# A change to a kernel

A Trainium2 kernel in Tile for eight cores. Each change is traced through the code before it is run; then its result is given, and at the end why.

## The inputs

From the reference program:

~~~python
kernel_name = 'mk_metaformer_d1_conv_nhwc256_r2_303303'
~~~

The reference program's inputs, by name, type and shape, before any split over the cores:

~~~text
x: bfloat16 [1, 64, 128, 128]
L0_conv_ln_w: bfloat16 [64, 128, 128]
L0_conv_ln_b: bfloat16 [64, 128, 128]
L0_conv_wq: bfloat16 [128, 64]
L0_conv_wk: bfloat16 [128, 64]
L0_conv_wv: bfloat16 [128, 64]
L0_conv_wb: bfloat16 [4, 64]
L0_conv_wg_w: bfloat16 [128, 64]
L0_conv_wg_b: bfloat16 [128]
L0_conv_wrep_w: bfloat16 [64, 128]
L0_conv_wrep_b: bfloat16 [64]
L0_ffn_Wg: bfloat16 [128, 8]
L0_ffn_bg: bfloat16 [8]
L0_ffn_W1: bfloat16 [8, 128, 512]
L0_ffn_b1: bfloat16 [8, 512]
L0_ffn_W2: bfloat16 [8, 512, 128]
L0_ffn_b2: bfloat16 [8, 128]
~~~

## The kernel

This version passes the check below.

~~~python
from contextlib import ExitStack
import concourse.bass as bass
import concourse.tile as tile
from concourse import mybir
from concourse.libnrt import PhysicalAddress, get_dma_mask_from_physical, logical_to_physical_core_id
from concourse.masks import make_identity
F32 = mybir.dt.float32
BF16 = mybir.dt.bfloat16
AF = mybir.ActivationFunctionType
ALU = mybir.AluOpType
AX = mybir.AxisListType
GROUPS = [list(range(8))]
NODE = 128
PSUM = bass.MemoryType.PSUM
def input_shard_spec():
    every = ("core_a", "core_b", "hbm")
    return {
        "x": (None, None, every, None),
        "L0_conv_ln_w": (None, every, None),
        "L0_conv_ln_b": (None, every, None),
    }
def kernel(tc, ins, outs):
    nc = tc.nc
    out = outs[0]
    V, S, T, G = nc.vector, nc.scalar, nc.tensor, nc.gpsimd
    def w(name):
        return ins["L0_" + name]
    with ExitStack() as es:
        const = es.enter_context(tc.tile_pool(name="const", bufs=1))
        work = es.enter_context(tc.tile_pool(name="work", bufs=2))
        psA = es.enter_context(tc.tile_pool(name="psA", bufs=3, space=PSUM))
        psB = es.enter_context(tc.tile_pool(name="psB", bufs=2, space=PSUM))
        def bankA(shape, dt, name):
            return psA.tile(shape, dt, name=name, tag="a")
        def bankB(shape, dt, name):
            return psB.tile(shape, dt, name=name, tag="b")
        PE, ACT, DVE = mybir.EngineType.PE, mybir.EngineType.Activation, mybir.EngineType.DVE
        es.enter_context(tc.manual_schedule(engines={PE}))
        ones = const.tile([128, 512], BF16, name="ones")
        V.memset(ones[:], 1.0)
        xs = const.tile([128, 8, 128], BF16, name="xs")
        lw = const.tile([128, 8, 128], BF16, name="lw")
        lb = const.tile([128, 8, 128], BF16, name="lb")
        for dst, src in ((xs, ins["x"][0]), (lw, w("conv_ln_w")), (lb, w("conv_ln_b"))):
            for ih in range(2):
                (nc.sync, nc.scalar)[ih].dma_start(out=dst[64 * ih:64 * ih + 64], in_=src[:, 8 * ih:8 * ih + 8, :])
            if dst is xs:
                S.preload_act_table_set("natural_log_exp_and_others")
        wn = const.tile([128, 4, 2, 64], BF16, name="wn")
        wb_n = const.tile([4, 2, 64], BF16, name="wb_n")
        wrep_n = const.tile([64, 128], BF16, name="wrep_n")
        gbr = const.tile([128, 128], BF16, name="gbr")
        rb16 = const.tile([128, 1], BF16, name="rb16")
        b1n = const.tile([32, 128], BF16, name="b1n")
        b2 = const.tile([8, 128], BF16, name="b2")
        Wg = const.tile([128, 8], BF16, name="Wg")
        bg = const.tile([1, 8], BF16, name="bg")
        W1 = const.tile([128, 8, 512], BF16, name="W1")
        W2 = const.tile([128, 8, 4, 128], BF16, name="W2")
        ident = const.tile([128, 128], BF16, name="ident")
        make_identity(nc, ident[:])
        V.memset(gbr[:], 0.0)
        for n, k in enumerate(("wv", "wg_w", "wq", "wk")):
            G.dma_start(out=wn[:, n], in_=w("conv_" + k)[:, :].unsqueeze(1).broadcast_to([128, 2, 64]))
        G.dma_start(out=wb_n[:], in_=w("conv_wb")[:, :].unsqueeze(1).broadcast_to([4, 2, 64]))
        for ih in range(2):
            nc.sync.dma_start(out=gbr[64 * ih:64 * ih + 1, :], in_=w("conv_wg_b")[:].unsqueeze(0))
        for ih in range(2):
            nc.sync.dma_start(out=rb16[64 * ih:64 * ih + 64], in_=w("conv_wrep_b")[:].unsqueeze(1))
        nc.sync.dma_start(out=wrep_n[:], in_=w("conv_wrep_w")[:, :])
        nc.sync.dma_start(out=Wg[:], in_=w("ffn_Wg")[:, :])
        nc.sync.dma_start(out=bg[:], in_=w("ffn_bg")[:].unsqueeze(0))
        nc.sync.dma_start(out=b1n[:], in_=w("ffn_b1")[:, :].rearrange("e (c p) -> (e c) p", p=128))
        nc.sync.dma_start(out=b2[:], in_=w("ffn_b2")[:, :])
        onesf = const.tile([128, 128], F32, name="onesf")
        V.memset(onesf[:], 1.0)
        eps1 = const.tile([128, 1], F32, name="eps1")
        V.memset(eps1[:], 1e-6)
        eps2 = const.tile([128, 1], F32, name="eps2")
        V.memset(eps2[:], 1e-5)
        VT = const.tile([128, 16, 4, 33], BF16, name="VT")
        V.memset(VT[:, :, :, 32:33], 1.0)
        nms = const.tile([128, 8, 2, 32], BF16, name="nms")
        V.memset(nms[:], 0.0)
        sel4 = const.tile([128, 4], BF16, name="sel4")
        V.tensor_add(sel4[:], ident[:, 0:4], ident[:, 32:36])
        V.tensor_add(sel4[:], sel4[:], ident[:, 64:68])
        V.tensor_add(sel4[:], sel4[:], ident[:, 96:100])
        sel = const.tile([128, 4, 128], BF16, name="sel")
        V.tensor_copy(sel[:], sel4[:].unsqueeze(2).broadcast_to([128, 4, 128]))
        dum = bankB([128, 512], F32, "dum")
        def busy(n):
            for _ in range(n):
                T.matmul(dum[:], lhsT=ones[:, 0:128], rhs=ones[:], start=True, stop=True)
        def stats(src, name):
            n = src.shape[1]
            st = work.tile([128, n, 6], F32, name=name + "st")
            mv = work.tile([128, n, 2], F32, name=name + "mv")
            for il in range(n):
                V.bn_stats(out=st[:, il, :], in_=src[:, il, :])
            for il in range(n):
                V.bn_aggr(out=mv[:, il, :], in_=st[:, il, :])
            return mv
        mv = stats(xs, "c")
        ln = work.tile([128, 8], F32, name="ln")
        ve = work.tile([128, 8], F32, name="ve")
        rs = work.tile([128, 8], F32, name="rs")
        S.activation(ln[:], mv[:, :, 1], AF.Ln, bias=eps1[:])
        S.activation(rs[:], ln[:], AF.Exp, scale=-0.5)
        y2b = work.tile([128, 8], F32, name="y2b")
        y2s = work.tile([128, 1], F32, name="y2s")
        V.tensor_scalar_add(ve[:], mv[:, :, 1], 1e-6)
        V.reciprocal(ve[:], ve[:])
        V.scalar_tensor_tensor(out=y2b[:], in0=ve[:], scalar=1.0, in1=mv[:, :, 1], op0=ALU.mult, op1=ALU.mult, accum_out=y2s[:])
        busy(13)
        pv = bankA([16, 1], F32, "pv")
        T.matmul(pv[:], lhsT=onesf[:, 0:16], rhs=y2s[:], start=True, stop=True)
        vmsg = work.tile([16, 1], F32, name="vmsg")
        V.tensor_copy(vmsg[:], pv[:])
        vall = work.tile([128, 1], F32, name="vall")
        bmsg = const.tile([16, 512], BF16, name="bmsg")
        Ball = const.tile([128, 512], BF16, name="Ball")
        BTall = const.tile([128, 8, 64], BF16, name="BTall")
        yw = const.tile([128, 8, 128], BF16, name="yw")
        nmr = work.tile([128, 8], F32, name="nmr")
        V.scalar_tensor_tensor(out=nmr[:], in0=mv[:, :, 0], scalar=-1.0, in1=rs[:], op0=ALU.mult, op1=ALU.mult)
        for il in range(8):
            if il % 3 == 2:
                S.activation(yw[:, il, :], xs[:, il, :], AF.Identity, scale=rs[:, il:il + 1], bias=nmr[:, il:il + 1])
            else:
                V.tensor_scalar(out=yw[:, il, :], in0=xs[:, il, :], scalar1=mv[:, il, 0:1],
                                scalar2=rs[:, il:il + 1], op0=ALU.subtract, op1=ALU.mult)
        for ic in range(2):
            V.tensor_mul(yw[:, 4 * ic:4 * ic + 4], yw[:, 4 * ic:4 * ic + 4], lw[:, 4 * ic:4 * ic + 4])
        wT = const.tile([128, 4, 128], BF16, name="wT")
        busy(3)
        pT = bankB([128, 4, 128], BF16, "pT")
        for n in range(4):
            T.transpose(pT[:, n, :], wn[:, n, :, :].rearrange("o t c -> o (t c)"), ident[:])
        S.copy(wT[:, 0:2], pT[:, 0:2])
        S.mul(wT[:, 2], pT[:, 2], float(32 ** -0.5))
        S.copy(wT[:, 3], pT[:, 3])
        wbT = const.tile([128, 4], BF16, name="wbT")
        pB = bankA([128, 4], BF16, "pB")
        T.transpose(pB[:], wb_n[:].rearrange("o t c -> o (t c)"), ident[0:4, 0:4])
        S.copy(wbT[:], pB[:])
        xn = const.tile([128, 8, 128], BF16, name="xn")
        BT = const.tile([128, 4, 16], BF16, name="BT")
        rg = const.tile([128, 1], F32, name="rg")
        QK = const.tile([128, 2, 16, 128], BF16, name="QK")
        Q, K = QK[:, 0], QK[:, 1]
        th = const.tile([128, 16, 128], BF16, name="th")
        def qkv(cs, eng):
            ps = {}
            for c in cs:
                ps[c] = bankA([128, 2, 512], F32, "pqk")
            for n in range(2):
                for c in cs:
                    ih, ic = divmod(c, 2)
                    p = slice(64 * ih, 64 * ih + 64)
                    T.matmul(ps[c][:, n], lhsT=wT[p, 2 + n, :], rhs=xn[p, 4 * ic:4 * ic + 4, :].rearrange("p a b -> p (a b)"),
                             start=True, stop=True)
            for c in cs:
                eng(QK[:, :, 4 * c:4 * c + 4, :].rearrange("p n a b -> p n (a b)"), ps[c][:])
        def gmm(dst, ih, ic):
            p = slice(64 * ih, 64 * ih + 64)
            T.matmul(dst, lhsT=ones[p, 0:128], rhs=gbr[p, :].unsqueeze(1).broadcast_to([64, 4, 128]),
                     start=True, stop=False, skip_group_check=True)
        def vgmm(dst, n, ih, ic, a):
            p = slice(64 * ih, 64 * ih + 64)
            T.matmul(dst[:, a, :], lhsT=xn[p, 4 * ic + a, :], rhs=wT[p, n, :], start=(n == 0), stop=(a == 3 or n == 0),
                     skip_group_check=True)
        def gates0():
            pgg = bankA([128, 2, 4, 128], F32, "pgg")
            for ih in range(2):
                gmm(pgg[:, ih], ih, 0)
            for a in range(4):
                for ih in range(2):
                    vgmm(pgg[:, ih], 1, ih, 0, a)
            rows = th[:].rearrange("p (t u a) c -> p t u a c", t=2, u=2)[:, :, 0]
            S.activation(rows, pgg[:], AF.Tanh, scale=0.5)
        def values0():
            pvv = bankA([128, 2, 4, 128], F32, "pvv")
            for a in range(4):
                for ih in range(2):
                    vgmm(pvv[:, ih], 0, ih, 0, a)
            for ih in range(2):
                V.tensor_copy(VT[:, 8 * ih:8 * ih + 4, :, 0:32], pvv[:, ih].rearrange("p a (h c) -> p a h c", h=4))
        def gates1(ih):
            pgg = bankB([128, 4, 128], F32, "pgg")
            gmm(pgg[:], ih, 1)
            for a in range(4):
                vgmm(pgg, 1, ih, 1, a)
            S.activation(th[:, 8 * ih + 4:8 * ih + 8], pgg[:], AF.Tanh, scale=0.5)
            V.tensor_scalar_add(th[:, 8 * ih + 4:8 * ih + 8], th[:, 8 * ih + 4:8 * ih + 8], 1.0)
        def values1(ih):
            pvv = bankB([128, 4, 128], F32, "pvv")
            for a in range(4):
                vgmm(pvv, 0, ih, 1, a)
            S.copy(VT[:, 8 * ih + 4:8 * ih + 8, :, 0:32], pvv[:].rearrange("p a (h c) -> p a h c", h=4))
        with tc.collective(replica_groups=GROUPS, shared_outs=[vall[:], Ball[:], BTall[:]], sems=3) as cc:
            inc = cc.remote_dma_broadcast_einops(vall[:], vmsg[:], remote_sem=cc.sems[0], repeat="R p f -> S (R p) f")
            cc.wait_inc(cc.sems[0], inc, acquire=[vall[:]])
            with tc.manual_schedule(engines={PE, ACT, DVE}):
                pg = bankA([128, 1], F32, "pg")
                T.matmul(pg[:], lhsT=onesf[:], rhs=vall[:], start=True, stop=True)
                S.activation(rg[:], pg[:], AF.Ln, scale=1.0 / (16 * 8192), bias=eps2[:])
                S.activation(rg[:], rg[:], AF.Exp, scale=-0.5)
                S.preload_act_table_set("exp_and_others")
                busy(4)
                pbt0 = bankA([128, 2, 512], F32, "pbt0")
                def half(ic):
                    sl = slice(4 * ic, 4 * ic + 4)
                    V.scalar_tensor_tensor(out=xn[:, sl], in0=yw[:, sl], scalar=rg[:], in1=lb[:, sl], op0=ALU.mult, op1=ALU.add)
                    for il in range(4 * ic, 4 * ic + 4):
                        for ih in range(2):
                            p = slice(64 * ih, 64 * ih + 64)
                            T.matmul(pbt0[:, ih, 4 * il:4 * il + 4], lhsT=xn[p, il, :], rhs=wbT[p, :], start=True, stop=True)
                half(0)
                qkv((0, 2), S.copy)
                half(1)
                V.tensor_copy(BT[:].rearrange("p h (t i) -> p t i h", t=2),
                              pbt0[:, :, 0:32].rearrange("p t (i h) -> p t i h", h=4))
                inc2 = cc.remote_dma_broadcast_einops(BTall[:], BT[:].rearrange("p h i -> p (h i)"), remote_sem=cc.sems[1],
                                                      repeat="R p f -> S p R f")
                pbm = bankB([16, 512], BF16, "pbm")
                for h in range(4):
                    T.transpose(pbm[:, 128 * h:128 * h + 128], BT[:, h, :], ident[:])
                last_bmsg = V.tensor_copy(bmsg[:], pbm[:])
                inc = cc.remote_dma_broadcast_einops(Ball[:], bmsg[:], remote_sem=cc.sems[2], repeat="R p f -> S (R p) f")
                qkv((1,), V.tensor_copy)
                gates0()
                qkv((3,), S.copy)
                values0()
            cc.wait_inc(cc.sems[1], inc2, acquire=[BTall[:]])
            cc.wait_inc(cc.sems[2], inc, acquire=[Ball[:]])
        for e in range(0, 8, 2):
            for dst, src in ((W1, w("ffn_W1")[e:e + 2].rearrange("e d h -> d e h")),
                             (W2, w("ffn_W2")[e:e + 2].rearrange("e (c p) d -> p e c d", p=128))):
                d = nc.sync.dma_start(out=dst[:, e:e + 2], in_=src)
                tc.add_manual_dep(d.ins, last_bmsg.ins.name,
                                  mybir.DependencyInfo(mybir.DependencyClass.Sync, mybir.DependencyReason.DATA), reason="queue")
        wrepT = const.tile([128, 64], BF16, name="wrepT")
        wrep_p = const.tile([64, 4, 32], BF16, name="wrep_p")
        G.tensor_copy(wrep_p[:], wrep_n[:].rearrange("o (c h) -> o h c", h=4))
        pW = bankB([128, 64], BF16, "pW")
        T.transpose(pW[:], wrep_p[:].rearrange("o h c -> o (h c)"), ident[0:64, 0:64])
        S.mul(wrepT[:], pW[:], 0.5)
        pb1 = bankB([128, 32], BF16, "pb1")
        T.transpose(pb1[:], b1n[:], ident[0:32, 0:32])
        b1T = const.tile([128, 32], F32, name="b1T")
        S.copy(b1T[:], pb1[:])
        rb = const.tile([128, 1], F32, name="rb")
        G.tensor_copy(rb[:], rb16[:])
        bg4 = const.tile([1, 4, 8], BF16, name="bg4")
        G.tensor_copy(bg4[:], bg[:].unsqueeze(1).broadcast_to([1, 4, 8]))
        t_all = const.tile([128, 8, 128], F32, name="t_all")
        tnT = const.tile([128, 8, 128], BF16, name="tnT")
        wd = const.tile([128, 8, 8], F32, name="wd")
        order = (0, 2, 1, 3)
        def bias(b, h):
            if b is Ball:
                return b[:, 128 * h:128 * h + 128].unsqueeze(1).broadcast_to([128, 4, 128])
            return b[:, :, 16 * h:16 * h + 16].unsqueeze(1).broadcast_to([128, 4, 8, 16])
        def hrow(u, z):
            h = 2 * (u % 2) + z
            return h, slice(32 * h, 32 * h + 32)
        s1t, s2t, PTt, ot_, o_ = {}, {}, {}, {}, {}
        def qk(u1, u2):
            if u1 < 8:
                s1t[u1] = bankA([128, 2, 4, 128], F32, "s1")
            if u2 >= 0:
                s2t[u2] = bankA([128, 2, 4, 128], F32, "s2")
            for a in range(4):
                for u, st, L, R in ((u1, s1t, Q, K), (u2, s2t, K, Q)):
                    if 0 <= u < 8:
                        for z in range(2):
                            h, hp = hrow(u, z)
                            i = 4 * order[u // 2] + a
                            T.matmul(st[u][:, z, a, :], lhsT=L[hp, i, :], rhs=R[hp, i, :], start=(a == 0), stop=False,
                                     tile_position=(32 * h, 0), skip_group_check=True)
        def mx(u):
            for z in range(2):
                T.matmul(s1t[u][:, z], lhsT=ident[:], rhs=bias(Ball, hrow(u, z)[0]), start=False, stop=True, skip_group_check=True)
            V.tensor_reduce(out=nms[:, u, :, 0:4], in_=s1t[u][:], axis=AX.X, op=ALU.max, negate=True)
        def ex(u):
            pm = bankB([64, 128], BF16, "pm")
            T.transpose(pm[:], nms[:, u].rearrange("p h i -> p (h i)"), ident[:])
            lo = 64 * (u % 2)
            nmT = work.tile([128, 128], BF16, name="nmT")
            S.copy(nmT[lo:lo + 64], pm[:])
            for z in range(2):
                T.matmul(s2t[u][:, z], lhsT=ident[:], rhs=bias(BTall, hrow(u, z)[0]), start=False, stop=False, skip_group_check=True)
            for a in range(4):
                for z in range(2):
                    h, hp = hrow(u, z)
                    T.matmul(s2t[u][:, z, a, :], lhsT=sel[hp, a, :], rhs=nmT[hp, :], start=False, stop=True,
                             tile_position=(32 * h, 0), skip_group_check=True)
            PTt[u] = work.tile([128, 2, 4, 128], BF16, name="PT")
            S.activation(PTt[u][:], s2t[u][:], AF.Exp)
        def pvm(u):
            g = order[u // 2]
            po = bankB([128, 4, 2, 33], F32, "po")
            for a in range(4):
                for z in range(2):
                    T.matmul(po[:, a, z, :], lhsT=PTt[u][:, z, a, :], rhs=VT[:, 4 * g + a, hrow(u, z)[0], :], start=True, stop=True)
            rz = work.tile([128, 4, 2], F32, name="rz")
            V.reciprocal(rz[:], po[:, :, :, 32])
            o1 = work.tile([128, 4, 2, 32], BF16, name="o1")
            V.tensor_tensor(out=o1[:], in0=po[:, :, :, 0:32], in1=rz[:].unsqueeze(3).broadcast_to([128, 4, 2, 32]), op=ALU.mult)
            if u % 2 == 0:
                o_[g] = work.tile([128, 4, 4, 32], BF16, name="o")
            hs = slice(2 * (u % 2), 2 * (u % 2) + 2)
            G.tensor_tensor(out=o_[g][:, :, hs, :], in0=o1[:],
                            in1=th[:, 4 * g:4 * g + 4, :].rearrange("p a (h c) -> p a h c", h=4)[:, :, hs, :], op=ALU.mult)
        def otr(g):
            pt = bankB([128, 4, 128], BF16, "pt")
            for a in range(4):
                T.transpose(pt[:, a, :], o_[g][:, a].rearrange("p h c -> p (h c)"), ident[:])
            ot_[g] = work.tile([128, 4, 128], BF16, name="ot", bufs=3)
            S.copy(ot_[g][:], pt[:])
        def wrep(ic):
            pr = bankB([128, 4, 128], F32, "pr")
            for ih in range(2):
                T.matmul(pr[64 * ih:64 * ih + 64], lhsT=wrepT[:], rhs=ot_[2 * ih + ic][:], start=True, stop=True,
                         tile_position=(0, 64 * ih))
            V.scalar_tensor_tensor(out=t_all[:, 4 * ic:4 * ic + 4, :], in0=pr[:], scalar=rb[:],
                                   in1=xs[:, 4 * ic:4 * ic + 4, :], op0=ALU.add, op1=ALU.add)
        def rstd_pool(mv):
            v = work.tile([128, 4], F32, name="nv")
            y = work.tile([128, 4], F32, name="ny")
            z = work.tile([128, 4], F32, name="nz")
            i32 = mybir.dt.int32
            V.tensor_scalar_add(v[:], mv[:, :, 1], 1e-5)
            V.tensor_scalar(out=z[:].bitcast(i32), in0=v[:].bitcast(i32), scalar1=1, scalar2=None, op0=ALU.logical_shift_right)
            V.tensor_scalar(out=y[:].bitcast(i32), in0=z[:].bitcast(i32), scalar1=-1, scalar2=0x5F3759DF, op0=ALU.mult, op1=ALU.add)
            for _ in range(2):
                G.tensor_mul(z[:], y[:], y[:])
                G.tensor_mul(z[:], z[:], v[:])
                G.tensor_scalar(out=z[:], in0=z[:], scalar1=-0.5, scalar2=1.5, op0=ALU.mult, op1=ALU.add)
                G.tensor_mul(y[:], y[:], z[:])
            return y
        def norm(ic, mv, rs):
            tn = work.tile([128, 4, 128], BF16, name="tn")
            for il in range(4):
                V.tensor_scalar(out=tn[:, il, :], in0=t_all[:, 4 * ic + il, :], scalar1=mv[:, il, 0:1],
                                scalar2=rs[:, il:il + 1], op0=ALU.subtract, op1=ALU.mult)
            return tn
        def tokens(ic, tn, eng):
            pt = bankB([128, 4, 128], BF16, "ptn")
            for il in range(4):
                T.transpose(pt[:, il, :], tn[:, il, :], ident[:])
            eng(tnT[:, 4 * ic:4 * ic + 4], pt[:])
        def gate(ic):
            sl = slice(4 * ic, 4 * ic + 4)
            pl = bankB([128, 4, 8], F32, "pl")
            T.matmul(pl[:], lhsT=ones[0:1, 0:128], rhs=bg4[:], start=True, stop=False, skip_group_check=True)
            for il in range(4):
                T.matmul(pl[:, il, :], lhsT=tnT[:, 4 * ic + il, :], rhs=Wg[:], start=False, stop=(il == 3), skip_group_check=True)
            lg = work.tile([128, 4, 8], F32, name="lg")
            V.tensor_copy(lg[:], pl[:])
            mx8 = work.tile([128, 4, 8], F32, name="mx8")
            for il in range(4):
                V.max(out=mx8[:, il, :], in_=lg[:, il, :])
            ms = work.tile([128, 4], F32, name="ms")
            V.tensor_add(ms[:], mx8[:, :, 0], mx8[:, :, 1])
            dl = work.tile([128, 4, 8], F32, name="dl")
            V.scalar_tensor_tensor(out=dl[:], in0=ms[:].unsqueeze(2).broadcast_to([128, 4, 8]), scalar=-0.5, in1=lg[:],
                                   op0=ALU.mult, op1=ALU.add)
            S.activation(dl[:], dl[:], AF.Tanh)
            mk = work.tile([128, 4, 8], F32, name="mk")
            V.tensor_tensor(out=mk[:], in0=lg[:], in1=mx8[:, :, 1:2].broadcast_to([128, 4, 8]), op=ALU.is_ge)
            V.tensor_scalar(out=dl[:], in0=dl[:], scalar1=0.5, scalar2=0.5, op0=ALU.mult, op1=ALU.add)
            V.tensor_mul(wd[:, sl], dl[:], mk[:])
            wdb = work.tile([128, 4, 8], BF16, name="wdb")
            V.tensor_copy(wdb[:], wd[:, sl])
            return wdb
        def wdt(wdb):
            pw = bankB([8, 4, 128], BF16, "pw")
            for il in range(4):
                T.transpose(pw[:, il, :], wdb[:, il, :], ident[:])
            wdT = work.tile([8, 4, 128], BF16, name="wdT")
            V.tensor_copy(wdT[:], pw[:])
            return wdT
        def addb2(ic, wdT):
            tsl = t_all[:, 4 * ic:4 * ic + 4, :]
            p2 = bankB([128, 4, 128], F32, "p2")
            for il in range(4):
                T.matmul(p2[:, il, :], lhsT=wdT[:, il, :], rhs=b2[:], start=True, stop=True)
            V.tensor_add(tsl, tsl, p2[:])
        res = const.tile([128, 8, 128], BF16, name="res")
        left = [8] * 8
        class Unit:
            def __init__(self, e, lo, n):
                self.e, self.lo, self.n, self.hs, self.py = e, lo, n, [], None
            def up(self, c):
                e, lo, n = self.e, self.lo, self.n
                ph = bankA([128, n, 128], F32, "ph")
                for q in range(0, n, 4):
                    m = min(4, n - q)
                    T.matmul(ph[:, q:q + m], lhsT=W1[:, e, 128 * c:128 * c + 128], rhs=tnT[:, lo + q:lo + q + m],
                             start=True, stop=True)
                hh = work.tile([128, n, 128], BF16, name="hh", bufs=10)
                S.activation(hh[:], ph[:], AF.Gelu, bias=b1T[:, 4 * e + c:4 * e + c + 1])
                self.hs.append(hh)
            def down_all(self):
                e, lo = self.e, self.lo
                py = bankB([128, 4, 128], F32, "py")
                for k in range(4):
                    for q in range(4):
                        T.matmul(py[:, q, :], lhsT=self.hs[k][:, q, :], rhs=W2[:, e, k, :], start=(k == 0 and q == 0),
                                 stop=(k == 3), skip_group_check=True)
                for q in range(4):
                    left[lo + q] -= 1
                    V.scalar_tensor_tensor(out=res[:, lo + q, :], in0=py[:, q, :], scalar=wd[:, lo + q, e:e + 1],
                                           in1=t_all[:, lo + q, :], op0=ALU.mult, op1=ALU.add)
            def down(self, c):
                e, n = self.e, self.n
                for q in range(n * c // 4, n * (c + 1) // 4):
                    if q % 4 == 0:
                        self.py = bankB([128, min(4, n - q), 128], F32, "py")
                    for k in range(4):
                        T.matmul(self.py[:, q % 4, :], lhsT=self.hs[k][:, q, :], rhs=W2[:, e, k, :], start=(k == 0), stop=(k == 3))
                    if q % 4 == 3 or q == n - 1:
                        for r in range(q - q % 4, q + 1):
                            b = self.lo + r
                            left[b] -= 1
                            V.scalar_tensor_tensor(out=(t_all if left[b] else res)[:, b, :], in0=self.py[:, r % 4, :],
                                                   scalar=wd[:, b, e:e + 1], in1=t_all[:, b, :], op0=ALU.mult, op1=ALU.add)
        pieces = ((0, 4), (4, 2), (6, 2))
        evs = [const.tile([128, 8, n * 128], BF16, name=f"every{lo}") for lo, n in pieces]
        def phys(logical, node):
            return logical_to_physical_core_id(logical, node, trn_type="TRN2")
        same = all(phys(c, 0) == phys(c, 1) for c in range(NODE))
        def arms(engine):
            for arm in tc.SwitchCoreId([engine], n=NODE if same else 4 * NODE):
                rank = arm.logical % 8
                node = arm.node_id_4 & 1
                cores = [phys((arm.logical - rank + r) % NODE, node) for r in range(8)]
                yield rank, PhysicalAddress.from_phys(cores[0]), [get_dma_mask_from_physical(c, cores[0]) for c in cores]
        def send(cc, *ks):
            for rank, to, masks in arms(mybir.EngineType.Pool):
                for k in ks:
                    lo, n = pieces[k]
                    cc.remote_dma(evs[k][:, rank, :], res[:, lo:lo + n].rearrange("p a b -> p (a b)"), remote_sem=cc.sems[k],
                                  pid=to.pnc, routing_id=to.rid, dma_engine_mask=masks[rank])
                for k in ks if rank == 0 else ():
                    cc.wait_inc(cc.sems[k], sum(bin(m).count("1") for m in masks), acquire=[evs[k][:]])
        def write(cc, *ks):
            for rank, _, masks in arms(mybir.EngineType.SP):
                for k in ks if rank == 0 else ():
                    lo, n = pieces[k]
                    for ih in range(2):
                        dst = out[0].rearrange("c (r h i) j -> h c r i j", r=8, h=2)[ih][:, :, lo:lo + n, :]
                        nc.sync.dma_start(out=dst, in_=evs[k][64 * ih:64 * ih + 64].rearrange("p r (i j) -> p r i j", i=n))
        with tc.collective(replica_groups=GROUPS, shared_outs=[e[:] for e in evs], sems=3) as cc:
            with tc.manual_schedule(engines={PE, ACT, DVE}):
                qk(0, -1)
                mx(0)
                for ih in range(2):
                    V.tensor_scalar_add(th[:, 8 * ih:8 * ih + 4], th[:, 8 * ih:8 * ih + 4], 1.0)
                for u in range(8):
                    qk(u + 1, u)
                    if u < 7:
                        mx(u + 1)
                    if u == 7:
                        mv0 = stats(t_all[:, 0:4, :], "t")
                        rs0 = rstd_pool(mv0)
                    ex(u)
                    if u == 6:
                        wrep(0)
                    if u:
                        pvm(u - 1)
                    if u in (1, 3):
                        gates1(u // 2)
                    if u in (2, 4):
                        values1(u // 2 - 1)
                    if u in (3, 5, 7):
                        otr(order[(u - 3) // 2])
                tn0 = norm(0, mv0, rs0)
                pvm(7)
                tokens(0, tn0, V.tensor_copy)
                units = [Unit(e, 4 * hf, 4) for hf in range(2) for e in range(4)] + [Unit(4, 0, 8)]
                units += [Unit(e, 4 * hf, 4) for hf in range(2) for e in range(5, 8)]
                last = units[-1]
                for k, u in enumerate(units):
                    for c in range(4):
                        u.up(c)
                        if k:
                            units[k - 1].down(c)
                        if (k, c) == (0, 1):
                            otr(3)
                        if (k, c) == (0, 2):
                            wdb = gate(0)
                        if (k, c) == (0, 3):
                            wrep(1)
                            mv1 = stats(t_all[:, 4:8, :], "t")
                            rs1 = rstd_pool(mv1)
                        if (k, c) == (1, 2):
                            wdT = wdt(wdb)
                        if (k, c) == (1, 3):
                            addb2(0, wdT)
                        if (k, c) == (2, 3):
                            tn1 = norm(1, mv1, rs1)
                        if (k, c) == (3, 1):
                            tokens(1, tn1, V.tensor_copy)
                        if (k, c) == (3, 3):
                            wdb = gate(1)
                        if (k, c) == (4, 3):
                            wdT = wdt(wdb)
                        if (k, c) == (5, 0):
                            addb2(1, wdT)
                    if u is units[-3]:
                        send(cc, 0)
                        write(cc, 0)
                last.down_all()
                send(cc, 1, 2)
                write(cc, 1, 2)
~~~

## The check

Each version is built for the chip and then run in the instruction-level simulator with its race detector on. The run must end, and the outputs must be finite and agree with the reference within bounds. A version can fail by a data race, a semaphore race, a deadlock, NaN or inf, wrong values, a read of memory that it has not written, or a refusal by the build. The simulator fills memory that was never written with NaN and refuses most reads of bytes that still belong to an earlier tile. Tile gives a tile its slot at its first write; tiles of one tag take their slots in the order in which the code first writes them, while other ready work may be reordered; a deadlock over slots is found when the kernel is built.

## Change 1, to the kernel above

~~~diff
--- before.py
+++ after.py
@@ -80,14 +80,14 @@
         V.memset(eps2[:], 1e-5)
         VT = const.tile([128, 16, 4, 33], BF16, name="VT")
         V.memset(VT[:, :, :, 32:33], 1.0)
-        nms = const.tile([128, 8, 2, 32], BF16, name="nms")
+        nms = const.tile([128, 8, 4, 32], BF16, name="nms")
         V.memset(nms[:], 0.0)
-        sel4 = const.tile([128, 4], BF16, name="sel4")
-        V.tensor_add(sel4[:], ident[:, 0:4], ident[:, 32:36])
-        V.tensor_add(sel4[:], sel4[:], ident[:, 64:68])
-        V.tensor_add(sel4[:], sel4[:], ident[:, 96:100])
-        sel = const.tile([128, 4, 128], BF16, name="sel")
-        V.tensor_copy(sel[:], sel4[:].unsqueeze(2).broadcast_to([128, 4, 128]))
+        sel2 = const.tile([128, 2], BF16, name="sel2")
+        V.tensor_add(sel2[:], ident[:, 0:2], ident[:, 32:34])
+        V.tensor_add(sel2[:], sel2[:], ident[:, 64:66])
+        V.tensor_add(sel2[:], sel2[:], ident[:, 96:98])
+        sel = const.tile([128, 2, 128], BF16, name="sel")
+        V.tensor_copy(sel[:], sel2[:].unsqueeze(2).broadcast_to([128, 2, 128]))
         dum = bankB([128, 512], F32, "dum")
         def busy(n):
             for _ in range(n):
@@ -120,7 +120,7 @@
         vall = work.tile([128, 1], F32, name="vall")
         bmsg = const.tile([16, 512], BF16, name="bmsg")
         Ball = const.tile([128, 512], BF16, name="Ball")
-        BTall = const.tile([128, 8, 64], BF16, name="BTall")
+        BTall = const.tile([128, 4, 8, 16], BF16, name="BTall")
         yw = const.tile([128, 8, 128], BF16, name="yw")
         nmr = work.tile([128, 8], F32, name="nmr")
         V.scalar_tensor_tensor(out=nmr[:], in0=mv[:, :, 0], scalar=-1.0, in1=rs[:], op0=ALU.mult, op1=ALU.mult)
@@ -179,13 +179,16 @@
                     vgmm(pgg[:, ih], 1, ih, 0, a)
             rows = th[:].rearrange("p (t u a) c -> p t u a c", t=2, u=2)[:, :, 0]
             S.activation(rows, pgg[:], AF.Tanh, scale=0.5)
-        def values0():
-            pvv = bankA([128, 2, 4, 128], F32, "pvv")
+        def values(ih, ic):
+            pvv = bankB([128, 4, 128], F32, "pvv")
             for a in range(4):
-                for ih in range(2):
-                    vgmm(pvv[:, ih], 0, ih, 0, a)
-            for ih in range(2):
-                V.tensor_copy(VT[:, 8 * ih:8 * ih + 4, :, 0:32], pvv[:, ih].rearrange("p a (h c) -> p a h c", h=4))
+                vgmm(pvv, 0, ih, ic, a)
+            g = 4 * (2 * ih + ic)
+            S.copy(VT[:, g:g + 4, :, 0:32], pvv[:].rearrange("p a (h c) -> p a h c", h=4))
+        def qk3(n):
+            pq = bankB([128, 512], F32, "pq")
+            T.matmul(pq[:], lhsT=wT[64:128, 2 + n, :], rhs=xn[64:128, 4:8, :].rearrange("p a b -> p (a b)"), start=True, stop=True)
+            S.copy(QK[:, n, 12:16, :].rearrange("p a b -> p (a b)"), pq[:])
         def gates1(ih):
             pgg = bankB([128, 4, 128], F32, "pgg")
             gmm(pgg[:], ih, 1)
@@ -193,11 +196,26 @@
                 vgmm(pgg, 1, ih, 1, a)
             S.activation(th[:, 8 * ih + 4:8 * ih + 8], pgg[:], AF.Tanh, scale=0.5)
             V.tensor_scalar_add(th[:, 8 * ih + 4:8 * ih + 8], th[:, 8 * ih + 4:8 * ih + 8], 1.0)
-        def values1(ih):
-            pvv = bankB([128, 4, 128], F32, "pvv")
+        order = (0, 2, 1, 3)
+        s1t, s2t, PTt, ot_, o_ = {}, {}, {}, {}, {}
+        def hrow(u, z):
+            h = 2 * (u % 2) + z
+            return h, slice(32 * h, 32 * h + 32)
+        def scores(u, tiles, L, R):
+            tiles[u] = bankA([128, 2, 4, 128], F32, "sc")
             for a in range(4):
-                vgmm(pvv, 0, ih, 1, a)
-            S.copy(VT[:, 8 * ih + 4:8 * ih + 8, :, 0:32], pvv[:].rearrange("p a (h c) -> p a h c", h=4))
+                for z in range(2):
+                    h, hp = hrow(u, z)
+                    i = 4 * order[u // 2] + a
+                    T.matmul(tiles[u][:, z, a, :], lhsT=L[hp, i, :], rhs=R[hp, i, :], start=(a == 0), stop=False,
+                             tile_position=(32 * h, 0), skip_group_check=True)
+        def bias(u, tiles, W):
+            for k in range(2):
+                for r in range(4):
+                    z = (r + k) % 2
+                    rp = slice(32 * r, 32 * r + 32)
+                    T.matmul(tiles[u][:, z, :, rp], lhsT=W(rp, hrow(u, z)[0]), rhs=ident[rp, rp].unsqueeze(1).broadcast_to([32, 4, 32]),
+                             start=False, stop=True, tile_position=(32 * r, 0), skip_group_check=True)
         with tc.collective(replica_groups=GROUPS, shared_outs=[vall[:], Ball[:], BTall[:]], sems=3) as cc:
             inc = cc.remote_dma_broadcast_einops(vall[:], vmsg[:], remote_sem=cc.sems[0], repeat="R p f -> S (R p) f")
             cc.wait_inc(cc.sems[0], inc, acquire=[vall[:]])
@@ -221,17 +239,18 @@
                 half(1)
                 V.tensor_copy(BT[:].rearrange("p h (t i) -> p t i h", t=2),
                               pbt0[:, :, 0:32].rearrange("p t (i h) -> p t i h", h=4))
-                inc2 = cc.remote_dma_broadcast_einops(BTall[:], BT[:].rearrange("p h i -> p (h i)"), remote_sem=cc.sems[1],
-                                                      repeat="R p f -> S p R f")
+                inc2 = cc.remote_dma_broadcast_einops(BTall[:], BT[:], remote_sem=cc.sems[1],
+                                                      repeat="R p h i -> S p h R i")
                 pbm = bankB([16, 512], BF16, "pbm")
                 for h in range(4):
                     T.transpose(pbm[:, 128 * h:128 * h + 128], BT[:, h, :], ident[:])
                 last_bmsg = V.tensor_copy(bmsg[:], pbm[:])
                 inc = cc.remote_dma_broadcast_einops(Ball[:], bmsg[:], remote_sem=cc.sems[2], repeat="R p f -> S (R p) f")
                 qkv((1,), V.tensor_copy)
+                scores(0, s1t, Q, K)
                 gates0()
-                qkv((3,), S.copy)
-                values0()
+                values(0, 0)
+                values(1, 0)
             cc.wait_inc(cc.sems[1], inc2, acquire=[BTall[:]])
             cc.wait_inc(cc.sems[2], inc, acquire=[Ball[:]])
         for e in range(0, 8, 2):
@@ -257,47 +276,25 @@
         t_all = const.tile([128, 8, 128], F32, name="t_all")
         tnT = const.tile([128, 8, 128], BF16, name="tnT")
         wd = const.tile([128, 8, 8], F32, name="wd")
-        order = (0, 2, 1, 3)
-        def bias(b, h):
-            if b is Ball:
-                return b[:, 128 * h:128 * h + 128].unsqueeze(1).broadcast_to([128, 4, 128])
-            return b[:, :, 16 * h:16 * h + 16].unsqueeze(1).broadcast_to([128, 4, 8, 16])
-        def hrow(u, z):
-            h = 2 * (u % 2) + z
-            return h, slice(32 * h, 32 * h + 32)
-        s1t, s2t, PTt, ot_, o_ = {}, {}, {}, {}, {}
-        def qk(u1, u2):
-            if u1 < 8:
-                s1t[u1] = bankA([128, 2, 4, 128], F32, "s1")
-            if u2 >= 0:
-                s2t[u2] = bankA([128, 2, 4, 128], F32, "s2")
-            for a in range(4):
-                for u, st, L, R in ((u1, s1t, Q, K), (u2, s2t, K, Q)):
-                    if 0 <= u < 8:
-                        for z in range(2):
-                            h, hp = hrow(u, z)
-                            i = 4 * order[u // 2] + a
-                            T.matmul(st[u][:, z, a, :], lhsT=L[hp, i, :], rhs=R[hp, i, :], start=(a == 0), stop=False,
-                                     tile_position=(32 * h, 0), skip_group_check=True)
         def mx(u):
+            bias(u, s1t, lambda rp, h: BTall[rp, h].rearrange("p r i -> p (r i)"))
+            V.tensor_reduce(out=nms[:, u, :, 0:2].rearrange("p a z -> p z a"), in_=s1t[u][:], axis=AX.X, op=ALU.max, negate=True)
+        def ex(u, extra=None):
+            pm = bankB([128, 128], BF16, "pm")
+            T.transpose(pm[:], nms[:, u].rearrange("p a z -> p (a z)"), ident[:])
+            nmT = work.tile([128, 128], BF16, name="nmT")
+            S.copy(nmT[:], pm[:])
+            scores(u, s2t, K, Q)
+            bias(u, s2t, lambda rp, h: Ball[rp, 128 * h:128 * h + 128])
             for z in range(2):
-                T.matmul(s1t[u][:, z], lhsT=ident[:], rhs=bias(Ball, hrow(u, z)[0]), start=False, stop=True, skip_group_check=True)
-            V.tensor_reduce(out=nms[:, u, :, 0:4], in_=s1t[u][:], axis=AX.X, op=ALU.max, negate=True)
-        def ex(u):
-            pm = bankB([64, 128], BF16, "pm")
-            T.transpose(pm[:], nms[:, u].rearrange("p h i -> p (h i)"), ident[:])
-            lo = 64 * (u % 2)
-            nmT = work.tile([128, 128], BF16, name="nmT")
-            S.copy(nmT[lo:lo + 64], pm[:])
-            for z in range(2):
-                T.matmul(s2t[u][:, z], lhsT=ident[:], rhs=bias(BTall, hrow(u, z)[0]), start=False, stop=False, skip_group_check=True)
-            for a in range(4):
-                for z in range(2):
-                    h, hp = hrow(u, z)
-                    T.matmul(s2t[u][:, z, a, :], lhsT=sel[hp, a, :], rhs=nmT[hp, :], start=False, stop=True,
-                             tile_position=(32 * h, 0), skip_group_check=True)
+                for a in range(4):
+                    ap = slice(32 * a, 32 * a + 32)
+                    T.matmul(s2t[u][:, z, a, :], lhsT=sel[ap, z, :], rhs=nmT[ap, :], start=False, stop=True,
+                             tile_position=(32 * a, 0), skip_group_check=True)
             PTt[u] = work.tile([128, 2, 4, 128], BF16, name="PT")
             S.activation(PTt[u][:], s2t[u][:], AF.Exp)
+            if extra:
+                extra()
         def pvm(u):
             g = order[u // 2]
             po = bankB([128, 4, 2, 33], F32, "po")
@@ -455,26 +452,23 @@
                         nc.sync.dma_start(out=dst, in_=evs[k][64 * ih:64 * ih + 64].rearrange("p r (i j) -> p r i j", i=n))
         with tc.collective(replica_groups=GROUPS, shared_outs=[e[:] for e in evs], sems=3) as cc:
             with tc.manual_schedule(engines={PE, ACT, DVE}):
-                qk(0, -1)
                 mx(0)
                 for ih in range(2):
                     V.tensor_scalar_add(th[:, 8 * ih:8 * ih + 4], th[:, 8 * ih:8 * ih + 4], 1.0)
+                later = (lambda: qk3(0), lambda: qk3(1), lambda: gates1(0), lambda: values(0, 1), lambda: gates1(1),
+                         lambda: values(1, 1), None, None)
                 for u in range(8):
-                    qk(u + 1, u)
                     if u < 7:
+                        scores(u + 1, s1t, Q, K)
                         mx(u + 1)
                     if u == 7:
                         mv0 = stats(t_all[:, 0:4, :], "t")
                         rs0 = rstd_pool(mv0)
-                    ex(u)
+                    ex(u, later[u])
                     if u == 6:
                         wrep(0)
                     if u:
                         pvm(u - 1)
-                    if u in (1, 3):
-                        gates1(u // 2)
-                    if u in (2, 4):
-                        values1(u // 2 - 1)
                     if u in (3, 5, 7):
                         otr(order[(u - 3) // 2])
                 tn0 = norm(0, mv0, rs0)
~~~

### Trace

1. Hunks in order.
 - `nms` becomes `[128, 8, 4, 32]`; `sel4`/`sel` become `sel2` and a `[128, 2, 128]` `sel`.
 - `BTall` becomes `[128, 4, 8, 16]`; its broadcast becomes `"R p h i -> S p h R i"`, still on `sems[1]`.
 - `values0`/`values1` merge into `values(ih, ic)` on tag `b`; `qk3(n)` on tag `b` replaces `qkv((3,), S.copy)`.
 - `scores` replaces `qk`, one tag `a` tile per call, two banks. `scores(0, s1t, Q, K)` moves into the first collective.
 - `bias` becomes eight K=32 matmuls at row tiles 0, 32, 64, 96. The `sel` matmuls use row tile `32 * a`. `ex` takes `extra`.
 - The main loop takes its side work from `later`.

2. Do the biases keep their values? `bias` yields out[m, n] = W[n, m] for n in `rp`, since `rhs` is the identity block. For s1, W is `BTall[n, h, (R i)]`, the transposed message of token n. The old term was `Ball[m, 128h+n]`, whose row m = 16R+i holds the transpose of `BT[n, h, i]`. These are equal. For s2, `Ball[n, 128h+m]` equals the old `BTall[m, R, 16h+i]` with n = 16R+i. The pairs (k, r) cover z = 0 and 1 once for each r. Values agree.

3. Does the maximum reach the right query? `nms[:, u, :, 0:2].rearrange("p a z -> p z a")` is [128, 2, 4], matching the reduction of `[128, 2, 4, 128]` on X. The transpose puts (a, z) on row 32a+z. `sel2[p, z]` is 1 exactly when p % 32 == z. So `sel[ap, z, :]` against `nmT[ap, :]` picks row 32a+z for every m. The other 30 rows of each block were cleared by `V.memset(nms[:], 0.0)`, and `S.copy(nmT[:], pm[:])` fills all 128 rows. No unwritten bytes are read.

4. Who writes QK group 3 before its first read? `qk3(0)` and `qk3(1)` run at the ends of `ex(0)` and `ex(1)`, writing `QK[:, n, 12:16, :]` from partitions 64:128 and tokens 4:8, which is c = 3. `order[3]` is 3, so the first reader is `scores(6, s1t, Q, K)` at u = 5. Closed by the `later` tuple.

5. Values and gates: `values(0, 0)` writes VT 0:4 and `values(1, 0)` writes 8:12 in the first collective. `values(0, 1)` comes at u = 3, before `pvm(4)` at u = 5. `values(1, 1)` comes at u = 5, before `pvm(6)` at u = 7. `gates1(0)` at u = 2 and `gates1(1)` at u = 4 precede the same readers. All are in time.

6. Can the three tag `a` slots deadlock? `pbt0` and two `pqk` tiles fill them. The third `pqk` and then sc0 follow evacuations that need nothing later. `pgg` takes a third slot while sc0 lives on. In the loop, s1[u+1] and s2[u] are live together; s1[u+1] is freed by its reduce and s2[u] by Exp. At most three are needed. For tag `b`, `pm`, the `extra` tile and `po` are each evacuated by an ACT or DVE instruction queued in the same order as the PE work. No cycle is found.

7. Broadcast and space: source `[128, 4, 16]` and destination `[128, 4, 8, 16]` match the einops names, and `acquire=[BTall[:]]` stays with `inc2`. `nms` grows from 1024 to 2048 bytes per partition; the old `sel` took 1024 bytes and the new one takes 512. Growth is small.

8. Accumulation flags: `start=(a == 0)` clears each z bank once on all four quadrants. Blocks a = 1..3 then find clear bits and overwrite; bias and `sel` find set bits and add. The two z values are separate 2 KiB banks, since 4·128 fp32 fill one. In program order the sums are right.

9. Is program order enough here? Suspicion: do different row tiles write the same bank with nothing between them? The Trainium skill's page "PSUM — Partial Sum Buffer" says different row tiles may not access one PSUM bank at the same time, that software must synchronise them, and that two such TensorE writes into one bank × quadrant raise the collision error, or give silently wrong sums for very narrow outputs.
 Earlier code, first: in `qk`, bank z takes only row tile 32h with h = 2(u%2)+z, and the old `sel` matmul for z used the same `hp`. The old bias spanned all 128 rows. Likewise `pgg[:, ih]` and `pbt0[:, ih]` give each 64-row tile its own bank. So that code has one partial row tile per bank.

10. New `bias`, u = 0, k = 0: r = 0 writes bank z = 0 from row tile 0; r = 1 writes z = 1 from 32; r = 2 writes z = 0 from 64; r = 3 writes z = 1 from 96. For k = 1: r = 0 to z = 1, r = 1 to z = 0, r = 2 to z = 1, r = 3 to z = 0. Each bank thus takes four row tiles. The alternation of z separates only neighbours; r = 0 and r = 2 share bank 0 with one matmul between them. Each streams 4·32 = 128 columns over all 128 output partitions, so quadrants coincide.

11. Could the queue still separate them? The skill's "TensorE: Matmul & The Clock Gate" gives starts about 4 ns apart for different row tiles, while 128 columns take about 53 ns warm. In-order start and end does not prevent that overlap. No instruction on another engine sits between them, and no semaphore is involved. Row tiles 0 and 64 therefore write bank 0 together.

12. The `sel` loop is stricter still: `for z in range(2): for a in range(4)` puts row tiles 0, 32, 64, 96 back to back into the same bank z, 128 columns each. The columns differ by a, but the rule goes by bank × quadrant. Against `bias` even the elements overlap: k = 1, r = 3 from row tile 96 accumulates into z = 0, columns 96:128 of every a, and the next instruction, `sel` with z = 0, a = 0 from row tile 0, accumulates into all 128 columns of block a = 0. Two read-modify-adds on the same words are ordered only by the queue.

13. Does Tile add the order? Its bank tracking serialises two engines; two TensorE instructions get queue order only, with row tiles the stated exception. `tiles[u]` is one tile with two banks, not one tile per row tile. Nothing printed closes the suspicion. It first arises in `mx(0)`, before any output, and recurs for every u.

14. Weighing: layout, indices, write-before-read, slots and semaphores hold. The one fault is concurrent row tiles writing a single PSUM bank, met first in `bias` of `mx(0)` and again in the `sel` loop on every unit. The forecast is a reported PSUM conflict between unordered TensorE writes. The remaining doubt is whether the detector covers two instructions of the same engine; if it does not, the arithmetic in program order would pass.

Verdict before the run: it fails with a data race (chance of passing: 35 in 100).

### Result

The version failed with a data race.

~~~text
concourse.bass_interp.WorkerRaceCondition: Worker process crashed during simulation: 3 (exit code 1), 5 (exit code 1), 6 (exit code 1)
Worker 3 raised bass_rust.PsumBankConflict: PSUM bank conflict (core 2): PE WRITE(sc_307) and the earlier PE WRITE(sc_307) both use PSUM bank 4, partitions 0-31, and nothing orders them: the earlier instruction is PE instruction #162 and engine PE is only synchronized with PE instructions through #156. PSUM collision: two Tensor Engine matmuls from different row tiles (stationary operands at SBUF partitions 0 and 64, tiling mode 32x128) write the same PSUM bank quadrant (partitions 0-127 and 0-127) without ordering. The PE array runs different row tiles of one tiling mode concurrently; on trn2 [cut]
Prior Instruction I-376 :  PE Matmult out=[dt.float32@sc_307_set:[[1024, 128], [128, 4], [1, 32]]] in=[dt.bfloat16@ident_131_set:[[128, 32], [0, 4], [1, 32]], dt.bfloat16@BTall_216_set:[[512, 32], [1, 128]]] start_tensor_calc=False stop_tensor_calc=True tile_size=(32, 128) tile_position=(0, 0) ldweights=False  layer=timed_kernel
Current Instruction I-378 :  PE Matmult out=[dt.float32@sc_307_set+64:[[1024, 128], [128, 4], [1, 32]]] in=[dt.bfloat16@ident_131_set+8256:[[128, 32], [0, 4], [1, 32]], dt.bfloat16@BTall_216_set+32768:[[512, 32], [1, 128]]] start_tensor_calc=False stop_tensor_calc=True tile_size=(32, 128) tile_position=(64, 0) ldweights=False  layer=timed_kernel
Prior Instruction Traceback:
File "kernel.py", line 455, in kernel
mx(0)
File "kernel.py", line 280, in mx
bias(u, s1t, lambda rp, h: BTall[rp, h].rearrange("p r i -> p (r i)"))
File "kernel.py", line 217, in bias
T.matmul(tiles[u][:, z, :, rp], lhsT=W(rp, hrow(u, z)[0]), rhs=ident[rp, rp].unsqueeze(1).broadcast_to([32, 4, 32]),
Curre
~~~

## Why change 1 failed

Another version passed the same check. Against the failing version (the hunks that bear on the fault; one other is left out):

~~~diff
--- before.py
+++ after.py
@@ -80,14 +80,14 @@
         V.memset(eps2[:], 1e-5)
         VT = const.tile([128, 16, 4, 33], BF16, name="VT")
         V.memset(VT[:, :, :, 32:33], 1.0)
-        nms = const.tile([128, 8, 4, 32], BF16, name="nms")
+        nms = const.tile([128, 8, 2, 32], BF16, name="nms")
         V.memset(nms[:], 0.0)
-        sel2 = const.tile([128, 2], BF16, name="sel2")
-        V.tensor_add(sel2[:], ident[:, 0:2], ident[:, 32:34])
-        V.tensor_add(sel2[:], sel2[:], ident[:, 64:66])
-        V.tensor_add(sel2[:], sel2[:], ident[:, 96:98])
-        sel = const.tile([128, 2, 128], BF16, name="sel")
-        V.tensor_copy(sel[:], sel2[:].unsqueeze(2).broadcast_to([128, 2, 128]))
+        sel4 = const.tile([128, 4], BF16, name="sel4")
+        V.tensor_add(sel4[:], ident[:, 0:4], ident[:, 32:36])
+        V.tensor_add(sel4[:], sel4[:], ident[:, 64:68])
+        V.tensor_add(sel4[:], sel4[:], ident[:, 96:100])
+        sel = const.tile([128, 4, 128], BF16, name="sel")
+        V.tensor_copy(sel[:], sel4[:].unsqueeze(2).broadcast_to([128, 4, 128]))
         dum = bankB([128, 512], F32, "dum")
         def busy(n):
             for _ in range(n):
@@ -209,13 +211,21 @@
                     i = 4 * order[u // 2] + a
                     T.matmul(tiles[u][:, z, a, :], lhsT=L[hp, i, :], rhs=R[hp, i, :], start=(a == 0), stop=False,
                              tile_position=(32 * h, 0), skip_group_check=True)
-        def bias(u, tiles, W):
-            for k in range(2):
-                for r in range(4):
-                    z = (r + k) % 2
-                    rp = slice(32 * r, 32 * r + 32)
-                    T.matmul(tiles[u][:, z, :, rp], lhsT=W(rp, hrow(u, z)[0]), rhs=ident[rp, rp].unsqueeze(1).broadcast_to([32, 4, 32]),
-                             start=False, stop=True, tile_position=(32 * r, 0), skip_group_check=True)
+        def bias_jk(u):
+            for r in range(4):
+                for z in range(2):
+                    h, hp = hrow(u, z)
+                    T.matmul(s1t[u][:, z, :, 32 * r:32 * r + 32], lhsT=BTall[hp, r].rearrange("p q i -> p (q i)"),
+                             rhs=ident[hp, hp].unsqueeze(1).broadcast_to([32, 4, 32]), start=False, stop=True,
+                             tile_position=(32 * h, 0), skip_group_check=True)
+        def bias_kj(u):
+            for r in range(4):
+                for z in range(2):
+                    h, hp = hrow(u, z)
+                    T.matmul(s2t[u][:, z].rearrange("p a (q r i) -> p a q r i", r=4, i=4)[:, :, :, r, :],
+                             lhsT=Ball[hp, 128 * r:128 * r + 128],
+                             rhs=ident[hp, hp].rearrange("p (q i) -> p q i", i=4).unsqueeze(1).broadcast_to([32, 4, 8, 4]),
+                             start=False, stop=False, tile_position=(32 * h, 0), skip_group_check=True)
         with tc.collective(replica_groups=GROUPS, shared_outs=[vall[:], Ball[:], BTall[:]], sems=3) as cc:
             inc = cc.remote_dma_broadcast_einops(vall[:], vmsg[:], remote_sem=cc.sems[0], repeat="R p f -> S (R p) f")
             cc.wait_inc(cc.sems[0], inc, acquire=[vall[:]])
@@ -239,13 +249,20 @@
                 half(1)
                 V.tensor_copy(BT[:].rearrange("p h (t i) -> p t i h", t=2),
                               pbt0[:, :, 0:32].rearrange("p t (i h) -> p t i h", h=4))
-                inc2 = cc.remote_dma_broadcast_einops(BTall[:], BT[:], remote_sem=cc.sems[1],
-                                                      repeat="R p h i -> S p h R i")
-                pbm = bankB([16, 512], BF16, "pbm")
-                for h in range(4):
-                    T.transpose(pbm[:, 128 * h:128 * h + 128], BT[:, h, :], ident[:])
-                last_bmsg = V.tensor_copy(bmsg[:], pbm[:])
-                inc = cc.remote_dma_broadcast_einops(Ball[:], bmsg[:], remote_sem=cc.sems[2], repeat="R p f -> S (R p) f")
+                V.tensor_copy(BT2[:].rearrange("p r h i -> p h r i"), BT[:].rearrange("p h (r i) -> p h r i", i=4))
+                pmv = bankB([128, 4, 16], F32, "pmv")
+                for r in range(4):
+                    for h in range(4):
+                        T.matmul(pmv[32 * h:32 * h + 32, r, :], lhsT=ident[:, 32 * r:32 * r + 32], rhs=BT[:, h, :], start=True,
+                                 stop=True, tile_position=(0, 32 * h), skip_group_check=True)
+                V.tensor_copy(btmsg[:], pmv[:])
+                inc2 = cc.remote_dma_broadcast_einops(BTall[:], btmsg[:], remote_sem=cc.sems[1], repeat="R p r i -> S p r R i")
+                pbm = bankB([16, 4, 128], BF16, "pbm")
+                for r in range(4):
+                    T.transpose(pbm[:, r, :], BT2[:, r].rearrange("p h i -> p (h i)"), ident[:])
+                last_bmsg = V.tensor_copy(bmsg[:], pbm[:].rearrange("p r k -> p (r k)"))
+                inc = cc.remote_dma_broadcast_einops(Ball[:], bmsg[:], remote_sem=cc.sems[2], repeat="R (h i) f -> S (h R i) f",
+                                                     sizes={"h": 4})
                 qkv((1,), V.tensor_copy)
                 scores(0, s1t, Q, K)
                 gates0()
@@ -277,20 +294,21 @@
         tnT = const.tile([128, 8, 128], BF16, name="tnT")
         wd = const.tile([128, 8, 8], F32, name="wd")
         def mx(u):
-            bias(u, s1t, lambda rp, h: BTall[rp, h].rearrange("p r i -> p (r i)"))
-            V.tensor_reduce(out=nms[:, u, :, 0:2].rearrange("p a z -> p z a"), in_=s1t[u][:], axis=AX.X, op=ALU.max, negate=True)
+            bias_jk(u)
+            V.tensor_reduce(out=nms[:, u, :, 0:4], in_=s1t[u][:], axis=AX.X, op=ALU.max, negate=True)
         def ex(u, extra=None):
-            pm = bankB([128, 128], BF16, "pm")
-            T.transpose(pm[:], nms[:, u].rearrange("p a z -> p (a z)"), ident[:])
+            pm = bankB([64, 128], BF16, "pm")
+            T.transpose(pm[:], nms[:, u].rearrange("p h i -> p (h i)"), ident[:])
+            lo = 64 * (u % 2)
             nmT = work.tile([128, 128], BF16, name="nmT")
-            S.copy(nmT[:], pm[:])
+            S.copy(nmT[lo:lo + 64], pm[:])
             scores(u, s2t, K, Q)
-            bias(u, s2t, lambda rp, h: Ball[rp, 128 * h:128 * h + 128])
-            for z in range(2):
-                for a in range(4):
-                    ap = slice(32 * a, 32 * a + 32)
-                    T.matmul(s2t[u][:, z, a, :], lhsT=sel[ap, z, :], rhs=nmT[ap, :], start=False, stop=True,
-                             tile_position=(32 * a, 0), skip_group_check=True)
+            bias_kj(u)
+            for a in range(4):
+                for z in range(2):
+                    h, hp = hrow(u, z)
+                    T.matmul(s2t[u][:, z, a, :], lhsT=sel[hp, a, :], rhs=nmT[hp, :], start=False, stop=True,
+                             tile_position=(32 * h, 0), skip_group_check=True)
             PTt[u] = work.tile([128, 2, 4, 128], BF16, name="PT")
             S.activation(PTt[u][:], s2t[u][:], AF.Exp)
             if extra:
~~~

The new `bias` picks the array's row tile from the token block r (`W(rp, ...)`, `ident[rp, rp]`, `tile_position=(32 * r, 0)`) while the bank follows `z = (r + k) % 2`. In `mx(0)`, k = 0, the r = 0 matmul (I-376, `tile_position=(0, 0)`) and the r = 2 matmul (I-378, `tile_position=(64, 0)`) both write the z = 0 bank of `sc_307` on all 128 output partitions. Between them stands only the r = 1 matmul into the other bank, and PE is synchronized only through #156 while the earlier write is #162. Their columns differ, which does not help.

The deciding rule is in the message and on the Trainium skill's PSUM page: different row tiles must not write one bank at the same time, and software must order them. Tile gives two TensorE writes only queue order.

The repair is a cure. `bias_jk` and `bias_kj` take `hp` and `tile_position=(32 * h, 0)`, with messages relaid so partitions carry the head. The `sel` loop returns to `sel[hp, a, :]`. Scores, bias and maximum for one z then all use one row tile per bank.

A chip would be harmed: that page measures error 1004 for such writes at four or more columns; these write 128.

The trace in hindsight. Steps 9 to 11 decided it; step 10 lists the very pair, r = 0 and r = 2 in bank z = 0. Step 9's "one partial row tile per bank" holds for the first kernel: bank z of a score tile received only row tile 32h from `qk` and the `sel` matmuls, and the `ident[:]` bias matmul there used all 128 rows, as the step itself says. Step 14's doubt, "whether the detector covers two instructions of the same engine", is settled: it does. The `sel` loop of step 12 is a likely second fault that this run did not reach; the passing version lacks it, since each bank there keeps `hp`.

To carry over. When a change splits matmuls into row tiles by `tile_position`, list for each PSUM bank every row tile that writes it: two different ones of one tiling mode that write the same bank quadrant with no ordering between them collide, even at disjoint columns.
